# A change to a kernel

A Trainium2 kernel in raw Bass. Each change is traced through the code before it is run; then its result is given, and at the end why.

## The kernel

This version passes the check below. Parts that the changes do not touch are left out, as marked.

~~~python
from contextlib import ExitStack
import numpy as np
import concourse.bass as bass
from concourse import mybir
from concourse.alu_op_type import AluOpType as ALU
F32 = mybir.dt.float32
F32R = mybir.dt.float32r
ACT = mybir.ActivationFunctionType
AX_X = mybir.AxisListType.X
AX_XY = mybir.AxisListType.XY
P = 128
class Scope:
# ... lines 13 to 22 left out
    def sb(self, name, shape, dt=F32):
        return self.stack.enter_context(self.nc.sbuf_tensor(f"{self.name}_{name}", shape, dt))
    def ps(self, name, shape):
        return self.stack.enter_context(self.nc.psum_tensor(f"{self.name}_{name}", shape, F32))
    def sem(self, name):
        self.sems.append(self.nc.alloc_semaphore(f"{self.name}_{name}"))
        return self.sems[-1]
# ... lines 30 to 33 left out
def product(nc, out, left, right, first, last):
    nc.tensor.matmul(out, left[0], right[0], start=first, stop=False)
    nc.tensor.matmul(out, left[0], right[1], start=False, stop=False)
    return nc.tensor.matmul(out, left[1], right[0], start=False, stop=last)
# ... lines 38 to 41 left out
class Context:
    def __init__(self, nc, scope, ctx_t):
        self.nc, self.ctx_t = nc, ctx_t
        _, _, KC, self.S = ctx_t.shape
# ... lines 46 to 59 left out
    def split_first(self, pool):
        for part in (self.hi, self.lo):
            self.nc.gpsimd.memset(part[:, :, self.S:self.SE].bitcast(F32), 0.0).then_inc(self.pad_set, 1)
        pool.wait_ge(self.pad_set, 2)
        for t in range(len(self.TILES)):
# ... lines 65 to 68 left out
            self.nc.gpsimd.tensor_tensor(lo, src, hi.bitcast(F32), ALU.subtract).then_inc(self.lo_set, 1)
class EarlyWeights:
    def __init__(self, nc, scope, wk, wv):
        self.nc, self.wk, self.wv = nc, wk, wv
        _, _, KC, D = wk.shape
# ... lines 74 to 95 left out
class OutputInputs:
    def __init__(self, scope, context, early, o_dram, wo):
        B, _, _, GL = o_dram.shape
        G, H = wo.shape[2:]
# ... lines 100 to 109 left out
def cross_attention(nc, context, early, following, wk, wv, bk, bv, ident, ones, q_dram, o_dram):
    B, _, KC, S = context.ctx_t.shape
    NKV = wk.shape[0]
    D = wk.shape[3]
# ... lines 114 to 116 left out
    NC = -(-S // P)
# ... lines 118 to 142 left out
    with Scope(nc, "xa") as sc:
# ... lines 144 to 149 left out
        v_hi, v_lo = sc.sb("v_hi", [P, NC, 2 * D], F32R), sc.sb("v_lo", [P, NC, 2 * D], F32R)
# ... lines 151 to 242 left out
        def _(pool):
# ... lines 244 to 261 left out
            def split_ctx(b, n):
                for t, (c, w) in enumerate(TILES):
# ... lines 264 to 270 left out
                    nc.gpsimd.tensor_tensor(lo, raw, hi.bitcast(F32), ALU.subtract).then_inc(ctx_lo_set, 1)
            def low(b, j, start=0):
                for p in range(start, NP):
                    pool.wait_ge(hi_set, unit(b, j) * NP + p + 1)
                    nc.gpsimd.tensor_tensor(by_chunk(pt_lo, p), scored(j, p).rearrange("p g q c -> p g c q"),
                                            by_chunk(pt_hi, p).bitcast(F32), ALU.subtract).then_inc(lo_set, 1)
            def sum_low(b, j):
                pool.wait_ge(sum_hi_set, unit(b, j) + 1)
                nc.gpsimd.tensor_tensor(sum_lo[:, :], sums[:, 1, :], sum_hi[:, :].bitcast(F32),
                                        ALU.subtract).then_inc(sum_lo_set, 1)
# ... lines 281 to 403 left out
        def _(act):
# ... lines 405 to 410 left out
            def value_tile(b, j, g):
# ... lines 412 to 415 left out
                nc.scalar.activation(v_hi[0:r, 2 * g:2 * g + m, :],
                                     kv_ps[0:r, n % 2, 0:m * 2 * D].rearrange("p (c d) -> p c d", c=m),
                                     ACT.Copy).then_inc(kv_hi, 1)
            def copies(b, j, start, until):
                for g in range(start, until):
# ... lines 421 to 423 left out
                    nc.scalar.activation(st[0:r, j % 2, g, :, 0:m].rearrange("p q c -> p c q"),
                                         s_ps[0:r, g % NSLOT, 0:m * NQ].rearrange("p (c q) -> p c q", c=m),
                                         ACT.Copy).then_inc(s_free, 1)
# ... lines 427 to 435 left out
            def high(b, j, p):
                act.wait_ge(exp_set, unit(b, j) * NP + p + 1)
                act.wait_ge(o_full, unit(b, j) + 1)
                nc.scalar.activation(by_chunk(pt_hi, p), scored(j, p).rearrange("p g q c -> p g c q"),
                                     ACT.Copy).then_inc(hi_set, 1)
            def sum_high(b, j):
# ... lines 442 to 445 left out
                nc.scalar.activation(sum_hi[:, :], sums[:, 1, :], ACT.Copy).then_inc(sum_hi_set, 1)
# ... lines 447 to 509 left out
        def _(dve):
            def key_tile(b, j, t):
# ... lines 512 to 514 left out
                nc.vector.scalar_tensor_tensor(
                    out=k_lo[:, c:c + w], in0=kv_ps[:, n % 2, 0:w], scalar=bk_sb[:, j % NKV:j % NKV + 1],
                    in1=k_hi[:, c:c + w].bitcast(F32), op0=ALU.add, op1=ALU.subtract).then_inc(kv_free, 1)
            def value_tile(b, j, g):
# ... lines 519 to 522 left out
                nc.vector.tensor_tensor(v_lo[0:r, 2 * g:2 * g + m, :],
                                        kv_ps[0:r, n % 2, 0:m * 2 * D].rearrange("p (c d) -> p c d", c=m),
                                        v_hi[0:r, 2 * g:2 * g + m, :].bitcast(F32),
                                        ALU.subtract).then_inc(kv_free, 1)
# ... lines 527 to 572 left out
            def low(b, j, p):
                dve.wait_ge(hi_set, unit(b, j) * NP + p + 1)
                nc.vector.tensor_tensor(by_chunk(pt_lo, p), scored(j, p).rearrange("p g q c -> p g c q"),
                                        by_chunk(pt_hi, p).bitcast(F32), ALU.subtract).then_inc(lo_dve, 1)
# ... lines 577 to 640 left out
    def __init__(self, eng, sem, start=0):
        self.eng, self.sem, self.count = eng, sem, start
# ... lines 643 to 646 left out
def layernorm_transposed(nc, name, x_sb, xt_hi, xt_lo, ident, load=None, prepare=None, eps=1e-5, batches=None):
    _, RT, H = x_sb.shape
    KC = H // P
    with Scope(nc, name) as sc:
# ... lines 651 to 678 left out
        def _(dve):
            step = Chain(dve, own)
            nc.vector.memset(eps_sb[:, :], eps).then_inc(eps_set, 1)
            def inverse(r):
# ... lines 683 to 685 left out
                nc.vector.tensor_scalar(xn[:, r, :], x_sb[:, r, :], mv[:, r, 0:1], rstd[:, r:r + 1],
                                        ALU.subtract, ALU.mult).then_inc(xn_set, 1)
# ... lines 688 to 697 left out
        def _(act):
# ... lines 699 to 703 left out
            for r in range(RT):
                act.wait_ge(t_full, r + 1)
                nc.scalar.activation(rows(xt_hi, r), bank(r), ACT.Copy).then_inc(hi_set, 1)
# ... lines 707 to 713 left out
class RowNorm:
    def __init__(self, nc, scope, x_sb, xt_hi, xt_lo, ident, t_ps, eps=1e-5):
        self.nc, self.x_sb, self.xt_hi, self.xt_lo, self.ident, self.t_ps, self.eps = (
            nc, x_sb, xt_hi, xt_lo, ident, t_ps, eps)
        _, RT, H = x_sb.shape
        self.RT, self.KC = RT, H // P
# ... lines 720 to 737 left out
    def scaled(self, dve, r):
# ... lines 739 to 741 left out
        self.nc.vector.tensor_scalar(self.xn[:, r, :], self.x_sb[:, r, :], self.mv[:, r, 0:1], self.rstd[:, r:r + 1],
                                     ALU.subtract, ALU.mult).then_inc(self.xn_set, 1)
# ... lines 744 to 754 left out
    def high(self, act, r):
        act.wait_ge(self.turned, r + 1)
        self.nc.scalar.activation(self.rows(self.xt_hi, r), self.bank(r), ACT.Copy).then_inc(self.xt_hi_set, 1)
# ... lines 758 to 767 left out
def queries(nc, x_sb, ident, xt_hi, xt_lo, wq, bq, q_dram, context, early):
    NKV, _, KC, GD = wq.shape
    D = P
    G = GD // D
    B = q_dram.shape[0]
    R = xt_hi.shape[2]
    with Scope(nc, "q") as sc:
# ... lines 775 to 820 left out
        def _(act):
# ... lines 822 to 824 left out
            def weights(j0, i):
                act.wait_ge(w_in[i], (j0 + 2) * 8)
                act.wait_ge(q_full, (j0 + i + 1) * G)
                nc.scalar.activation(w_hi[:, i], raw[:, i], ACT.Copy).then_inc(w_hi_set, 1)
# ... lines 829 to 836 left out
        def _(dve):
            def low(n, i):
                dve.wait_ge(w_hi_set, n + 1)
                nc.vector.tensor_tensor(w_lo[:, i], raw[:, i], w_hi[:, i].bitcast(F32),
                                        ALU.subtract).then_inc(w_lo_set, 1)
# ... lines 842 to 860 left out
def attention_output(nc, x_sb, early, o_dram, wo, bo):
    B, NKV, D, GL = o_dram.shape
    G, H = wo.shape[2:]
    L = GL // G
    RT = B * L // P
    with Scope(nc, "wo") as sc:
# ... lines 867 to 883 left out
        def _(sp):
            sp.dma_start(bo_sb[:, :], bo.rearrange("(a n) -> a n", a=1).broadcast_to([P, H])).then_inc(bias_in, 16)
# ... lines 886 to 896 left out
        def _(act):
            with act.Fori(0, NKV // 2) as h:
                j0 = 2 * h
                for i in range(2):
                    act.wait_ge(a_in[i], (h + 1) * IN[i])
                    act.wait_ge(used, j0 + i + 1)
                    for g in range(G):
                        nc.scalar.activation(heads(o_hi, i)[:, g], spread(i)[:, g], ACT.Copy)
                        nc.scalar.activation(w_hi[:, i, g], weight(i, g), ACT.Copy).then_inc(hi_set, 1)
        @block.vector
        def _(dve):
            dve.sem_inc(lo_set, 2 * G)
            with dve.Fori(0, NKV // 2) as h:
                j0 = 2 * h
                for i in range(2):
                    for g in range(G):
# ... lines 913 to 915 left out
                        nc.vector.tensor_tensor(w_lo[:, i, g], weight(i, g), w_hi[:, i, g].bitcast(F32),
                                                ALU.subtract).then_inc(lo_set, 1)
# ... lines 918 to 925 left out
        def _(pe):
            pe.sem_inc(used, 2)
            def pair(j0, first, last):
                for i in range(2):
                    for g in range(G):
                        pe.wait_ge(lo_set, (j0 + i + 2) * G + g + 1)
                        for r in range(RT):
                            rs = slice(r * P, (r + 1) * P)
# ... lines 934 to 945 left out
def mamba_project(nc, x_sb, ident, xt_hi, xt_lo, w_in, conv_w, conv_b, w_x, u_sb, gate_sb, ssm_sb, B):
    DC, _, _, KC, _ = w_in.shape
    K = conv_w.shape[2]
    N = w_x.shape[2]
    R = xt_hi.shape[2]
    RT = R // P
    L = R // B
    with Scope(nc, "mp") as sc:
# ... lines 954 to 990 left out
        def _(pe):
            def ssm(c):
# ... lines 993 to 995 left out
                for r in range(RT):
                    rs = slice(r * P, (r + 1) * P)
# ... lines 998 to 1000 left out
            for c in range(DC):
                pe.wait_ge(w_lo_set, c + 1)
                for part in range(2):
                    if c >= 2:
                        pe.wait_ge((x_read, gate_read)[part], c - 1)
# ... lines 1006 to 1015 left out
        def _(act):
            def weights(c):
# ... lines 1018 to 1020 left out
                nc.scalar.activation(w_hi[:, c % 2], raw[:, c % 2], ACT.Copy).then_inc(w_hi_set, 1)
            def silu(c):
# ... lines 1023 to 1028 left out
                nc.scalar.activation(u_hi[:, c % 2], u_sb[:, c, :], ACT.Copy).then_inc(u_hi_set, 1)
            act.wait_ge(pad_set, 1)
            for c in range(DC):
# ... lines 1032 to 1036 left out
                nc.scalar.activation(xpad[:, c % 2, :, K - 1:], xg_ps[:, 2 * (c % 2), :].rearrange("p (b l) -> p b l", b=B),
                                     ACT.Copy).then_inc(x_read, 1)
# ... lines 1039 to 1044 left out
        def _(dve):
            step = Chain(dve, conv)
            def u_low(c):
                dve.wait_ge(u_hi_set, c + 1)
                nc.vector.tensor_tensor(u_lo[:, c % 2], u_sb[:, c, :], u_hi[:, c % 2].bitcast(F32),
                                        ALU.subtract).then_inc(u_lo_set, 1)
            dve.wait_ge(small_in, 48)
            for c in range(DC + 1):
                if 0 < c < DC:
                    dve.wait_ge(w_hi_set, c + 1)
                    nc.vector.tensor_tensor(w_lo[:, c % 2], raw[:, c % 2], w_hi[:, c % 2].bitcast(F32),
                                            ALU.subtract).then_inc(w_lo_set, 1)
# ... lines 1057 to 1084 left out
def mamba_parameters(nc, ssm_sb, u_sb, w_dt, b_dt, a_log, d_skip, ident, b_all, b_diag, c_all, dt_sb, dtu, a_sb, dk, work,
                     bc_dram, b_in, c_in, eps=1e-6):
    _, RT, N = ssm_sb.shape
    NS, DC, R = c_all.shape[1], dt_sb.shape[1], dt_sb.shape[2]
    RANK = N - 2 * NS
    HN = NS // len(b_in)
    with Scope(nc, "mr") as sc:
# ... lines 1092 to 1110 left out
        def _(sp):
# ... lines 1112 to 1119 left out
            for h in range(NS // HN):
                for at, (t, sem) in enumerate(((b_all, b_in), (c_all, c_in))):
# ... lines 1122 to 1128 left out
        def _(pool):
# ... lines 1130 to 1132 left out
            nc.gpsimd.tensor_tensor(wd_lo[:, :], wd_raw[0:RANK, :], wd_hi[0:RANK, :].bitcast(F32),
                                    ALU.subtract).then_inc(wd_set, 1)
# ... lines 1135 to 1146 left out
        def _(dve):
# ... lines 1148 to 1155 left out
            for i, (a, n) in enumerate(segments):
                for to in ((0, RANK) if i == 0 else (RANK + a,)):
                    nc.vector.tensor_tensor(nrm[:, :, to:to + n], ssm_sb[:, :, a:a + n],
                                            ms[:, :, i:i + 1].broadcast_to([P, RT, n]), ALU.mult).then_inc(nrm_set, 1)
# ... lines 1160 to 1162 left out
            nc.vector.tensor_tensor(n_both[RANK:2 * RANK, :], t_ps[RANK:2 * RANK, :], n_both[RANK:2 * RANK, :].bitcast(F32),
                                    ALU.subtract).then_inc(n_lo_set, 1)
# ... lines 1165 to 1189 left out
        def _(act):
# ... lines 1191 to 1193 left out
            nc.scalar.activation(n_both[:, :], t_ps[0:2 * RANK, :], ACT.Copy).then_inc(n_hi_set, 1)
# ... lines 1195 to 1206 left out
def mamba_scan(nc, u_sb, gate_sb, b_all, b_diag, c_all, b_in, c_in, dt_sb, dtu, a_sb, dk, d_bu, h_c, w_out, wo_raw, ident):
    DC, R = dt_sb.shape[1:]
    NS = c_all.shape[1]
    RT = b_diag.shape[2]
    DB, HN, B, L = d_bu.shape[1:]
    NH = NS // HN
# ... lines 1213 to 1228 left out
    with Scope(nc, "ms") as sc:
# ... lines 1230 to 1233 left out
        next_in, zero_set, dtu_set, da_set, dbu_set, dbu_full, h_set, hc_dve, hc_pool, y_full, y_out, y_set = (
            sc.sem(n) for n in ("next_in", "zero_set", "dtu_set", "da_set", "dbu_set", "dbu_full", "h_set",
# ... lines 1236 to 1255 left out
        def _(act):
# ... lines 1257 to 1271 left out
            def keep_turned(c):
# ... lines 1273 to 1275 left out
                nc.scalar.activation(dtu_t[:, c % 2], y_ps[:, c % 2, :].rearrange("p (r d) -> p r d", r=RT),
                                     ACT.Copy).then_inc(dtu_t_set, 1)
            act.wait_ge(zero_set, 1)
# ... lines 1279 to 1288 left out
        def _(pool):
# ... lines 1290 to 1303 left out
            nc.gpsimd.memset(zero[:, :, :, :], 0.0).then_inc(zero_set, 1)
# ... lines 1305 to 1403 left out
def mamba_output(nc, x_sb, y_sb, raw, following):
    DC, R = y_sb.shape[1:]
    H = raw.shape[2]
    RT = R // P
    with Scope(nc, "mo") as sc:
# ... lines 1409 to 1418 left out
        def _(act):
            for c in range(DC):
                nc.scalar.activation(y_hi[:, c, :], y_sb[:, c, :], ACT.Copy).then_inc(hi_set, 1)
                nc.scalar.activation(w_hi[:, c, :], raw[:, c, :], ACT.Copy).then_inc(hi_set, 1)
        @block.vector
        def _(dve):
            for c in range(DC):
                dve.wait_ge(hi_set, 2 * c + 2)
                nc.vector.tensor_tensor(y_lo[:, c, :], y_sb[:, c, :], y_hi[:, c, :].bitcast(F32), ALU.subtract)
                nc.vector.tensor_tensor(w_lo[:, c, :], raw[:, c, :], w_hi[:, c, :].bitcast(F32),
                                        ALU.subtract).then_inc(lo_set, 1)
# ... lines 1430 to 1434 left out
        def _(pe):
            for c in range(DC):
                pe.wait_ge(lo_set, c + 1)
                for r in range(RT):
                    rs = slice(r * P, (r + 1) * P)
# ... lines 1440 to 1443 left out
def mamba(nc, x_sb, ident, B, w_in, conv_w, conv_b, w_x, w_dt, b_dt, a_log, d_skip, w_out,
          following):
    RT = x_sb.shape[1]
    H = x_sb.shape[2]
    R = RT * P
    DC = w_in.shape[0]
    NS = a_log.shape[2]
    with Scope(nc, "mamba") as sc:
        u_sb, gate_sb = sc.sb("u", [P, DC, R]), sc.sb("gate", [P, DC, R])
        wo_raw = sc.sb("wo_raw", [P, DC, H])
        with Scope(nc, "mamba_a") as sc1:
            ssm_sb = sc1.sb("ssm", [P, RT, w_x.shape[2]])
            with Scope(nc, "mamba_x") as sc2:
                xt_hi, xt_lo = sc2.sb("xt_hi", [P, H // P, R], F32R), sc2.sb("xt_lo", [P, H // P, R], F32R)
# ... lines 1458 to 1474 left out
class TernaryWeights:
    def __init__(self, nc, scope, w, bias):
        self.nc, self.w, self.bias = nc, w, bias
        KC, H = w.shape[1:]
        self.tern_r = scope.sb("tern_r", [P, KC, H], F32R)
        self.tot, self.scale = scope.sb("tot", [P, 2]), scope.sb("scale", [P, 1])
        self.part, self.few = scope.sb("part", [P, 2]), scope.sb("few", [P, 1])
# ... lines 1482 to 1487 left out
    def make(self, dve):
        nc, raw, neg, tern, part = self.nc, self.raw, self.neg, self.tern, self.part
# ... lines 1490 to 1500 left out
    def totals(self, pe, bank, ones):
        pe.wait_ge(self.part_set, 1)
        self.nc.tensor.matmul(bank[:, 0:2], ones[:, :], self.part[:, :], start=True, stop=True).then_inc(self.tot_full, 1)
# ... lines 1504 to 1512 left out
def ternary_linear(nc, x_sb, xt_hi, xt_lo, weights, ones):
    KC, H = weights.w.shape[1:]
    R = xt_hi.shape[2]
    RT = R // P
    with Scope(nc, "tl") as sc:
# ... lines 1518 to 1538 left out
        def _(pe):
            weights.totals(pe, tot_ps, ones)
            for r in range(RT):
                rs = slice(r * P, (r + 1) * P)
# ... lines 1543 to 1547 left out
def context_attention(nc, x_sb, xt, ctx, ident):
    B, S, H = ctx.shape
    KC, L = xt.shape[1], xt.shape[4]
    BR = P // L
    SE = S + S % 2
    NC = -(-S // P)
# ... lines 1554 to 1569 left out
        for part in range(len(PARTS)):
# ... lines 1571 to 1581 left out
    with Scope(nc, "ca") as sc:
# ... lines 1583 to 1637 left out
        def _(pool):
            def low(b, g):
# ... lines 1640 to 1642 left out
                nc.gpsimd.tensor_tensor(n_lo[0:r, a:z, :], nat[0:r, b % 2, a:z, :],
                                        n_hi[0:r, a:z, :].bitcast(F32), ALU.subtract).then_inc(lo_set, 1)
# ... lines 1645 to 1652 left out
        def _(pe):
# ... lines 1654 to 1663 left out
            def score_part(b, t, part):
                c, w = TILES[t]
                if part == 0:
# ... lines 1667 to 1669 left out
                for k in range(KC)[PARTS[part]]:
# ... lines 1671 to 1679 left out
                if part == len(PARTS) - 1:
# ... lines 1681 to 1703 left out
            def step(b, has1, has2):
# ... lines 1705 to 1707 left out
                if has1:
                    for kind, at, part in SCORES:
                        if kind == "s":
                            score_part(b + 1, at, part)
# ... lines 1712 to 1746 left out
        def _(act):
            def high(b, c):
                r = rows(c)
                act.wait_ge(t_full, b * NC + c + 1)
                nc.scalar.activation(t_hi[:, :, c * P:c * P + r], transposed(c, r), ACT.Copy).then_inc(t_hi_set, 1)
            def natural(b, g):
                hi, src = natural_high(act, b, g)
                nc.scalar.activation(hi, src, ACT.Copy).then_inc(hi_act, 1)
            def step(b, has1, has2):
# ... lines 1756 to 1758 left out
                if has1:
                    for kind, at, part in SCORES:
# ... lines 1761 to 1776 left out
                if has1:
                    for g, a, z, r, last in pt_parts():
                        act.wait_ge(pt_full, (b + 1) * NB + g + 1)
                        nc.scalar.activation(pt[0:r, a:z, 0, :], bank(g, a, z, r), ACT.Copy).then_inc(pt_hi_set, 1)
# ... lines 1781 to 1785 left out
        def _(dve):
            parts = list(pt_parts())
            def low(b, c):
                r = rows(c)
                dve.wait_ge(t_hi_set, b * NC + c + 1)
                nc.vector.tensor_tensor(t_lo[:, :, c * P:c * P + r], transposed(c, r),
                                        t_hi[:, :, c * P:c * P + r].bitcast(F32), ALU.subtract).then_inc(t_free, 1)
            def natural_low(b, g):
# ... lines 1794 to 1798 left out
                nc.vector.tensor_tensor(n_lo[0:r, a:z, :], nat[0:r, b % 2, a:z, :],
                                        n_hi[0:r, a:z, :].bitcast(F32), ALU.subtract).then_inc(lo_last, 1)
# ... lines 1801 to 1808 left out
            def inverse(b):
                p, _ = place(b)
                dve.wait_ge(exp_set, b + 1)
                nc.vector.reciprocal(rden[p, b % BR:b % BR + 1], den[:, :]).then_inc(rden_set, 1)
            def residual(b):
# ... lines 1814 to 1816 left out
                for part in range(2):
                    if part:
                        dve.wait_ge(x_part, b + 1)
                    end = nc.vector.scalar_tensor_tensor(
                        out=x_sb[p, r, :], in0=c_ps[part * L:(part + 1) * L, :], scalar=rden[p, b % BR:b % BR + 1],
                        in1=x_sb[p, r, :], op0=ALU.mult, op1=ALU.add)
                    end.then_inc(c_free if part else x_part, 1)
            def step(b, has1, has2):
# ... lines 1825 to 1828 left out
                if has1:
                    for kind, at, part in SCORES:
                        if kind == "t":
                            low(n, at)
                        elif part == len(PARTS) - 1:
# ... lines 1834 to 1847 left out
                if has1:
                    for at, (g, a, z, r, last) in enumerate(parts):
                        dve.wait_ge(pt_hi_set, n * len(parts) + at + (1 if last else 2))
                        ins = nc.vector.tensor_tensor(pt[0:r, a:z, 1, :], bank(g, a, z, r),
                                                      pt[0:r, a:z, 0, :].bitcast(F32), ALU.subtract)
# ... lines 1853 to 1861 left out
class OctonionWeights:
    def __init__(self, nc, scope, given):
# ... lines 1864 to 1867 left out
        KC = given["sign_in"].shape[1]
        self.O, self.D8, self.KC, self.MAIN = O, D8, KC, given["w_down"].shape[0]
# ... lines 1870 to 1878 left out
        self.part, self.tot = scope.sb("part", [P, 4]), scope.sb("tot", [P, 4])
        self.scale, self.half, self.nhalf = (scope.sb(n, [P, 3]) for n in ("scale", "half", "nhalf"))
        self.w_in = [scope.sem(f"w_in{i}") for i in range(4)]
        self.sign_in_set, self.zero_set, self.part_set, self.tot_full, self.own, self.own_up, \
            self.own_down, self.up_tern, self.gate_tern, self.late_set, self.left_set, self.down_tern, self.down_set = (
            scope.sem(n) for n in ("sign_in_set", "zero_set", "part_set", "tot_full", "own", "own_up",
# ... lines 1885 to 1898 left out
    def zero(self, eng):
        eng.memset(self.rest[:, :, :, :], 0.0).then_inc(self.zero_set, 1)
    def load(self, sp):
# ... lines 1902 to 1908 left out
        sp.wait_ge(self.zero_set, 1)
# ... lines 1910 to 1912 left out
    def magnitude(self, act, spare, i):
# ... lines 1914 to 1920 left out
        self.nc.scalar.activation(spare[:, 0:w.shape[1]], w, ACT.Abs,
                                  accum_out=self.part[:, i:i + 1]).then_inc(self.part_set, 1)
    def totals(self, pe, bank, ones):
        pe.wait_ge(self.part_set, 4)
        self.nc.tensor.matmul(bank[:, 0:4], ones[:, :], self.part[:, :], start=True, stop=True).then_inc(self.tot_full, 1)
# ... lines 1926 to 1938 left out
    def ternary(self, step, w, spare, at):
        w = w.rearrange("p k o -> p (k o)")
        step(self.nc.vector.scalar_tensor_tensor(out=w, in0=w, scalar=self.half[:, at:at + 1], in1=spare[:, 0:w.shape[1]],
                                                 op0=ALU.is_gt, op1=ALU.subtract))
    def permuted(self, eng, out, src, sign, mask):
        n = out.shape[2]
        if mask == 0:
            return eng.tensor_tensor(out, src, sign.unsqueeze(2).broadcast_to([out.shape[0], 8, n]), ALU.mult)
# ... lines 1947 to 1949 left out
        for v in range(8):
# ... lines 1951 to 1953 left out
            to = (slice(None), *(x if b else slice(None) for x, b in zip(v, bits)))
            frm = (slice(None), *(1 - x if b else slice(None) for x, b in zip(v, bits)))
            sg = g[to]
            end = eng.tensor_tensor(o[to], s[frm], sg.unsqueeze(len(sg.shape)).broadcast_to([*sg.shape, n]), ALU.mult)
# ... lines 1958 to 1967 left out
    def spread_block(self, i, c):
        for kc in range(self.KC):
            end = self.nc.scalar.activation(self.main(i)[:, kc, c], self.raw[i][:, c ^ (2 * kc), 0:self.MAIN], ACT.Copy,
# ... lines 1971 to 1979 left out
def self_attention(nc, x_sb, xt_hi, xt_lo, w_qkv, w_o, rotary, head_mask, causal, ident, ones, B, NH, weights):
    RT, H = x_sb.shape[1:]
    KC = H // P
    R = RT * P
    L = R // B
    BR = P // L
    HD = H // NH
    HC = P // HD
    HP = P // L
    SCALE = float(HD) ** -0.5
    with Scope(nc, "sa") as top:
        qz_hi, qz_lo = (t[:, 0:RT * KC * BR * P].rearrange("p (r k b c) -> p r k b c", r=RT, k=KC, b=BR)
                        for t in weights.tern)
        kt_hi, kt_lo = (top.sb(n, [P, RT, KC, P], F32R) for n in ("kt_hi", "kt_lo"))
        v_hi, v_lo = (top.sb(n, [P, B, H], F32R) for n in ("v_hi", "v_lo"))
        hm, cm = top.sb("hm", [P, HC]), top.sb("cm", [P, L])
        with Scope(nc, "sa1") as sc:
            raw = sc.sb("raw", [P, 2, KC, H])
            w_hi, w_lo = sc.sb("w_hi", [P, 3, KC, H], F32R), sc.sb("w_lo", [P, 3, KC, H], F32R)
            rot = sc.sb("rot", [P, 3])
            w_in = [sc.sem(f"w_in{i}") for i in range(3)]
# ... lines 2001 to 2007 stand in the diff
                sp.dma_start(rot[:, :], rotary).then_inc(small_in, 16)
                sp.dma_start(hm[:, :], head_mask).then_inc(small_in, 16)
                sp.dma_start(cm[:, :], causal).then_inc(small_in, 16)
            def prepare(pool):
# ... lines 2012 to 2018 stand in the diff
            v_ps = sc.ps("v_ps", [P, 2, 512])
# ... lines 2020 to 2027 stand in the diff
                sp.dma_start(raw[:, 0], w_qkv[2]).then_inc(w_in[2], 16)
            @block.gpsimd
            def _(pool):
                nc.gpsimd.memset(qz_hi[:, :, :, :, :].bitcast(F32), 0.0).then_inc(zero_set, 1)
# ... lines 2032 to 2044 stand in the diff
                    pe.wait_ge(r_set, 2 * n + 2)
                    if n >= 2:
                        pe.wait_ge(t_free, n - 1)
                    for k in range(KC):
                        end = nc.tensor.transpose(t_ps[:, n % 2, k * P:(k + 1) * P], r_sb[:, n % 2, k * P:(k + 1) * P],
                                                  ident[:, :])
                    end.then_inc(t_full, 1)
                for n, (i, r) in enumerate(units):
                    pe.wait_ge(w_lo_set, i + 1)
                    if n >= 2:
                        pe.wait_ge(r_set, 2 * n - 2)
                    for k in range(KC):
                        rs = slice(r * P, (r + 1) * P)
                        end = product(nc, p_ps[:, n % 2, :], (xt_hi[:, k, rs], xt_lo[:, k, rs]),
                                      (w_hi[:, i, k, :], w_lo[:, i, k, :]), k == 0, k == KC - 1)
                    end.then_inc(p_full, 1)
                    if n > 0:
# ... lines 2062 to 2074 stand in the diff
                i, r = units[n]
                if i:
                    return [(kt_hi[:, r], kt_lo[:, r], bank.rearrange("p (k c) -> p k c", k=KC))]
                v = bank.rearrange("p (k b l) -> p b k l", k=KC, b=BR)
                return [(qz_hi[:, r, :, b, b * L:(b + 1) * L], qz_lo[:, r, :, b, b * L:(b + 1) * L], v[:, b])
                        for b in range(BR)]
            @block.scalar
            def _(act):
                for i in range(1, 3):
                    act.wait_ge(w_in[i], 16)
                    nc.scalar.activation(w_hi[:, i], raw[:, i % 2], ACT.Copy).then_inc(w_hi_set, 1)
                act.wait_ge(small_in, 48)
                act.wait_ge(zero_set, 2)
                def high(n):
                    act.wait_ge(t_full, n + 1)
                    for hi, _, src in turned(n, t_ps[:, n % 2, :]):
                        end = nc.scalar.activation(hi, src, ACT.Copy)
                    end.then_inc(t_hi_set, 1)
                for n in range(len(units)):
                    act.wait_ge(p_full, n + 1)
                    if n >= 2:
                        act.wait_ge(r_set, 2 * n - 2)
                    nc.scalar.activation(a_sb[:, n % 2, :], p_ps[:, n % 2, :], ACT.Copy,
                                         scale=rot[:, 0:1]).then_inc(a_set, 1)
                    if n > 0:
# ... lines 2100 to 2109 stand in the diff
                for i in range(1, 3):
                    dve.wait_ge(w_hi_set, i + 1)
                    nc.vector.tensor_tensor(w_lo[:, i], raw[:, i % 2], w_hi[:, i].bitcast(F32),
                                            ALU.subtract).then_inc(w_lo_set, 1)
                dve.wait_ge(small_in, 48)
                def low_part(n):
                    dve.wait_ge(t_hi_set, n + 1)
                    for hi, lo, src in turned(n, t_ps[:, n % 2, :]):
                        end = nc.vector.tensor_tensor(lo, src, hi.bitcast(F32), ALU.subtract)
                    end.then_inc(t_free, 1)
                for n in range(len(units)):
                    src = p_ps[:, n % 2, :].rearrange("p (m e) -> p e m", e=2)
                    a = a_sb[:, n % 2, :].rearrange("p (m e) -> p e m", e=2)
                    out = r_sb[:, n % 2, :].rearrange("p (m e) -> p e m", e=2)
                    dve.wait_ge(a_set, n + 1)
                    if n >= 2:
                        dve.wait_ge(t_full, n - 1)
                    nc.vector.scalar_tensor_tensor(out=out[:, 0], in0=src[:, 1], scalar=rot[:, 2:3], in1=a[:, 0],
                                                   op0=ALU.mult, op1=ALU.add).then_inc(r_set, 1)
                    nc.vector.scalar_tensor_tensor(out=out[:, 1], in0=src[:, 0], scalar=rot[:, 1:2], in1=a[:, 1],
                                                   op0=ALU.mult, op1=ALU.add).then_inc(r_set, 1)
# ... lines 2131 to 2141 stand in the diff
        wo_hi, wo_lo = top.sb("wo_hi", [P, KC, H], F32R), top.sb("wo_lo", [P, KC, H], F32R)
        with Scope(nc, "sa2") as sc:
            kb_hi, kb_lo = (sc.sb(n, [P, 2, BR, HC, L], F32R) for n in ("kb_hi", "kb_lo"))
            NS = 3
            s_sb = sc.sb("s_sb", [P, NS, HC, L])
            nmx, sm, rs_ = sc.sb("nmx", [P, 2, HC]), sc.sb("sm", [P, 2, HC]), sc.sb("rs", [P, 2, HC])
            pt_hi, pt_lo = (sc.sb(n, [P, 2, HC // HP, P], F32R) for n in ("pt_hi", "pt_lo"))
            s_ps = sc.ps("s_ps", [P, 2, 512])
            t_ps = sc.ps("t_ps", [P, 2, 512])
            o_ps = sc.ps("o_ps", [L, 2, BR, 512])
            kb_hi_set, kb_lo_set, s_full, s_read, d_set, e_set, r_set, p_set, t_full, t_hi_set, t_lo_set = (
# ... lines 2153 to 2160 left out
            def wide(t):
                return t.unsqueeze(2).broadcast_to([P, HC, L])
            def blocks(eng, out, kt, n, sem):
                r, c = units[n]
                for b in range(BR):
                    end = eng.tensor_tensor(out[:, n % 2, b], kt[:, r, c, b * L:(b + 1) * L].bitcast(F32).unsqueeze(1)
                                            .broadcast_to([P, HC, L]), wide(hm[:, :]), ALU.mult)
# ... lines 2168 to 2173 left out
            def _(pool):
                blocks(nc.gpsimd, kb_hi, kt_hi, 0, kb_hi_set)
                weights.zero(nc.gpsimd)
                for n in range(NU + 1):
# ... lines 2178 to 2186 left out
                    if 2 <= n < 2 + KC:
                        k = n - 2
                        pool.wait_ge(wo_hi_set, 1)
                        nc.gpsimd.tensor_tensor(wo_lo[:, k, :], wo_raw[:, k, :], wo_hi[:, k, :].bitcast(F32),
                                                ALU.subtract).then_inc(wo_lo_set, 1)
            @block.tensor
            def _(pe):
                def scores(n):
# ... lines 2195 to 2199 left out
                    for b in range(BR):
                        end = product(nc, s_ps[:, n % 2, :], (qz_hi[:, r, c, b, :], qz_lo[:, r, c, b, :]),
                                      (kb_hi[:, n % 2, b].rearrange("p h l -> p (h l)"),
                                       kb_lo[:, n % 2, b].rearrange("p h l -> p (h l)")), b == 0, b == BR - 1)
                    end.then_inc(s_full, 1)
                def attend(n):
# ... lines 2206 to 2209 left out
                    for i in range(HC // HP):
                        end = nc.tensor.transpose(t_ps[:, n % 2, i * P:(i + 1) * P],
                                                  s_sb[:, n % NS, i * HP:(i + 1) * HP, :].rearrange("p h l -> p (h l)"),
                                                  ident[:, :])
                    end.then_inc(t_full, 1)
                def values(n):
# ... lines 2216 to 2219 left out
                    for b in range(BR):
                        for i in range(HC // HP):
                            cs = slice(c * P + i * HP * HD, c * P + (i + 1) * HP * HD)
                            ls = slice(b * L, (b + 1) * L)
                            end = product(nc, o_ps[:, r % 2, b, cs], (pt_hi[:, n % 2, i, ls], pt_lo[:, n % 2, i, ls]),
                                          (v_hi[:, r * BR + b, cs], v_lo[:, r * BR + b, cs]), True, True)
# ... lines 2226 to 2237 left out
            def high(act, n):
# ... lines 2239 to 2241 left out
                nc.scalar.activation(pt_hi[:, n % 2].rearrange("p i c -> p (i c)"), t_ps[:, n % 2, :],
                                     ACT.Copy).then_inc(t_hi_set, 1)
            @block.scalar
            def _(act):
                act.wait_ge(wo_in, 16)
                nc.scalar.activation(wo_hi[:, :, :], wo_raw[:, :, :], ACT.Copy).then_inc(wo_hi_set, 1)
# ... lines 2248 to 2261 left out
            def _(dve):
                def softmax(n):
# ... lines 2264 to 2267 left out
                    ins = nc.vector.scalar_tensor_tensor(
                        out=s, in0=s_ps[:, n % 2, :].rearrange("p (h l) -> p h l", h=HC), scalar=SCALE,
                        in1=cm[:, :].unsqueeze(1).broadcast_to([P, HC, L]), op0=ALU.mult, op1=ALU.add)
# ... lines 2271 to 2276 left out
                def low(n):
                    dve.wait_ge(t_hi_set, n + 1)
                    nc.vector.tensor_tensor(pt_lo[:, n % 2].rearrange("p i c -> p (i c)"), t_ps[:, n % 2, :],
                                            pt_hi[:, n % 2].rearrange("p i c -> p (i c)").bitcast(F32),
                                            ALU.subtract).then_inc(t_lo_set, 1)
                def output(r):
                    dve.wait_ge(o_full, (r + 1) * KC)
                    nc.vector.tensor_copy(o_sb[:, r * BR:(r + 1) * BR, :], o_ps[:, r % 2]).then_inc(o_free, 1)
# ... lines 2285 to 2300 left out
        with Scope(nc, "sa3") as sc:
# ... lines 2302 to 2306 left out
            norm = RowNorm(nc, sc, x_sb, xt_hi, xt_lo, ident, t_ps)
# ... lines 2308 to 2315 left out
            def _(pe):
                def project(r):
                    pe.wait_ge(lo_set, r + 1)
                    rs = slice(r * P, (r + 1) * P)
                    for k in range(KC):
                        end = product(nc, ps[:, r, :], (ot_hi[:, k, rs], ot_lo[:, k, rs]),
                                      (wo_hi[:, k, :], wo_lo[:, k, :]), k == 0, k == KC - 1)
                    end.then_inc(done, 1)
                for r in range(RT):
                    for k in range(KC):
                        for b in range(BR):
                            o = k * P + b * L
                            end = nc.tensor.transpose(t_ps[:, r, o:o + L], o_sb[:, r * BR + b, k * P:(k + 1) * P],
# ... lines 2329 to 2337 left out
            def _(act):
                for r in range(RT):
                    act.wait_ge(t_full, r + 1)
                    nc.scalar.activation(ot_hi[:, :, r * P:(r + 1) * P], t_ps[:, r, :].rearrange("p (k c) -> p k c", k=KC),
                                         ACT.Copy).then_inc(hi_set, 1)
# ... lines 2343 to 2357 left out
            def _(dve):
                step = Chain(dve, weights.own_up)
                def low(r):
                    dve.wait_ge(hi_set, r + 1)
                    rs = slice(r * P, (r + 1) * P)
                    nc.vector.tensor_tensor(ot_lo[:, :, rs], t_ps[:, r, :].rearrange("p (k c) -> p k c", k=KC),
                                            ot_hi[:, :, rs].bitcast(F32), ALU.subtract).then_inc(lo_set, 1)
# ... lines 2365 to 2390 left out
def octonion_ffn(nc, x_sb, xt_hi, xt_lo, weights):
    RT, H = x_sb.shape[1:]
    KC, FC, width, scale = weights.KC, weights.FC, weights.width, weights.scale
    R = RT * P
    with Scope(nc, "fo") as sc:
# ... lines 2396 to 2408 left out
        def _(pe):
            def down(c):
# ... lines 2411 to 2413 left out
                for r in range(RT):
                    rs = slice(r * P, (r + 1) * P)
                    t = tern_d[0:w, c].rearrange("p k o -> p (k o)")
                    nc.tensor.matmul(ps[:, r, :], h_hi[0:w, c % 2, rs], t, start=c == 0, stop=False)
                    end = nc.tensor.matmul(ps[:, r, :], h_lo[0:w, c % 2, rs], t, start=False, stop=c == FC - 1)
# ... lines 2419 to 2422 left out
            for c in range(FC):
                w = width(c)
                for i in range(2):
                    if c >= 2:
                        pe.wait_ge((g_set, u_read)[i], c - 1)
                    for k in range(KC):
# ... lines 2429 to 2434 left out
                        nc.tensor.matmul(o, t, xt_hi[:, k, :], start=k == 0, stop=False)
                        end = nc.tensor.matmul(o, t, xt_lo[:, k, :], start=False, stop=k == KC - 1)
# ... lines 2437 to 2442 left out
        def _(act):
            def high(c):
# ... lines 2445 to 2448 left out
                nc.scalar.activation(h_hi[0:w, c % 2, :], h_sb[0:w, c % 2, :], ACT.Copy).then_inc(h_hi_set, 1)
# ... lines 2450 to 2462 left out
        def _(dve):
            step = Chain(dve, weights.own_down)
            rest = weights.rest[:, :, :, :].rearrange("p c k o -> p (c k) o")
            for part in (weights.down[:, :, :], rest):
                weights.below(step, part, spare, 2)
                weights.ternary(step, part, spare, 2)
                dve.sem_inc(weights.down_tern, 1)
            def low(c):
                w = width(c)
                dve.wait_ge(h_hi_set, c + 1)
                nc.vector.tensor_tensor(h_lo[0:w, c % 2, :], h_sb[0:w, c % 2, :], h_hi[0:w, c % 2, :].bitcast(F32),
                                        ALU.subtract).then_inc(h_lo_set, 1)
# ... lines 2475 to 2492 left out
def attention_constants(L, HD):
    step = np.arange(P) % L
    angle = step.astype(np.float32)
    return {
        "rotary": np.stack([np.cos(angle), np.sin(angle), -np.sin(angle)], 1),
        "head_mask": (np.arange(P)[:, None] // HD == np.arange(P // HD)).astype(np.float32),
# ... lines 2499 to 2510 left out
def perceiver(nc, x, ctx, ctx_t, identity, xa, ma, fl, sa, of, out):
    B = ctx.shape[0]
    _, RT, H = x.shape
    R = RT * P
# ... lines 2515 to 2518 left out
    with Scope(nc, "all") as sc:
# ... lines 2520 to 2530 left out
        def normalised(name, stage, plain=True):
            with Scope(nc, name) as s:
                xt_hi, xt_lo = s.sb("xt_hi", [P, H // P, R], F32R), s.sb("xt_lo", [P, H // P, R], F32R)
# ... lines 2534 to 2561 left out
def kernel(**inputs):
# ... lines 2563 to 2567 left out
    def rows(w, shape=None):
# ... lines 2569 to 2571 left out
    B, L, H = i["x"].shape
    S = i["ctx_4096"].shape[1]
    NKV, D, NH = 8, 128, 32
# ... lines 2575 to 2647 left out
~~~

## The check

Each version is built for the chip and then run in the instruction-level simulator with its race detector on. The run must end, and the outputs must be finite and agree with the reference within bounds. A version can fail by a data race, a semaphore race, a deadlock, NaN or inf, wrong values, a read of memory that it has not written, or a refusal by the build. The simulator fills memory that was never written with NaN and refuses most reads of bytes that still belong to an earlier tile.

## Change 1, to the kernel above

~~~diff
--- before.py
+++ after.py
@@ -2001,7 +2001,7 @@
             small_in, w_hi_set, w_lo_set, p_full, a_set, r_set, zero_set, t_full, t_hi_set, t_free = (
                 sc.sem(n) for n in ("small_in", "w_hi_set", "w_lo_set", "p_full", "a_set", "r_set",
                                     "zero_set", "t_full", "t_hi_set", "t_free"))
-            xd_set, v_full, v_hi_set, v_free = (sc.sem(n) for n in ("xd_set", "v_full", "v_hi_set", "v_free"))
+            v_full, v_near_set, v_hi_set, v_free = (sc.sem(n) for n in ("v_full", "v_near_set", "v_hi_set", "v_free"))
             def load(sp):
                 for i in range(2):
                     sp.dma_start(raw[:, i], w_qkv[i]).then_inc(w_in[i], 16)
@@ -2012,7 +2012,7 @@
                 pool.wait_ge(w_in[0], 16)
                 split_on_pool(nc, pool, w_hi[:, 0], w_lo[:, 0], raw[:, 0], w_hi_set, 1).then_inc(w_lo_set, 1)
             layernorm_transposed(nc, "sa_ln", x_sb, xt_hi, xt_lo, ident, load, prepare)
-            xd = sc.sb("xd", [P, 2, 2, KC, HP, L], F32R)
+            v_near = sc.sb("v_near", [P, 2, H], F32R)
             a_sb = sc.sb("a_sb", [P, 2, H])
             r_sb = sc.sb("r_sb", [P, 2, H])
             p_ps = sc.ps("p_ps", [P, 2, 512])
@@ -2020,8 +2020,8 @@
             t_ps = sc.ps("t_ps", [P, 2, 512])
             block = sc.block()
             units = [(i, r) for r in range(RT) for i in range(2)]
-            def of_part(t, h):
-                return t[h * L:(h + 1) * L].rearrange("p (m h d) -> p m h d", h=HP, d=HD)[:, :, h]
+            def of_heads(t, part, h):
+                return t[part * L:(part + 1) * L].rearrange("p (m h d) -> p m h d", h=HP, d=HD)[:, :, h]
             @block.sync
             def _(sp):
                 sp.wait_ge(w_lo_set, 1)
@@ -2032,13 +2032,6 @@
                 nc.gpsimd.memset(qz_lo[:, :, :, :, :].bitcast(F32), 0.0).then_inc(zero_set, 1)
                 nc.gpsimd.memset(v_hi[:, :, :].bitcast(F32), 0.0).then_inc(zero_set, 1)
                 nc.gpsimd.memset(v_lo[:, :, :].bitcast(F32), 0.0).then_inc(zero_set, 1)
-                for b in range(B):
-                    if b >= 2:
-                        pool.wait_ge(v_full, b - 1)
-                    for i, t in enumerate((xt_hi, xt_lo)):
-                        nc.gpsimd.tensor_scalar(xd[:, b % 2, i], t[:, :, b * L:(b + 1) * L].bitcast(F32).unsqueeze(2)
-                                                .broadcast_to([P, KC, HP, L]), 1.0, 1.0,
-                                                ALU.mult, ALU.mult).then_inc(xd_set, 1)
             @block.tensor
             def _(pe):
                 def transposes(n):
@@ -2062,13 +2055,12 @@
                         transposes(n - 1)
                 transposes(len(units) - 1)
                 pe.wait_ge(w_lo_set, 3)
-                for b in range(B):
-                    if b >= 2:
-                        pe.wait_ge(v_free, b - 1)
-                    pe.wait_ge(xd_set, 2 * b + 2)
+                for r in range(RT):
+                    if r >= 2:
+                        pe.wait_ge(v_free, r - 1)
                     for k in range(KC):
-                        rows = [xd[:, b % 2, i, k].rearrange("p h l -> p (h l)") for i in range(2)]
-                        end = product(nc, v_ps[:, b % 2, :], rows,
+                        rs = slice(r * P, (r + 1) * P)
+                        end = product(nc, v_ps[:, r % 2, :], (xt_hi[:, k, rs], xt_lo[:, k, rs]),
                                       (w_hi[:, 2, k, :], w_lo[:, 2, k, :]), k == 0, k == KC - 1)
                     end.then_inc(v_full, 1)
             def turned(n, bank):
@@ -2100,10 +2092,16 @@
                         high(n - 1)
                 high(len(units) - 1)
                 act.wait_ge(zero_set, 4)
-                for b in range(B):
-                    act.wait_ge(v_full, b + 1)
-                    for h in range(HP):
-                        end = nc.scalar.activation(of_part(v_hi[:, b, :], h), of_part(v_ps[:, b % 2, :], h), ACT.Copy)
+                for r in range(RT):
+                    act.wait_ge(v_full, r + 1)
+                    if r >= 2:
+                        act.wait_ge(v_free, r - 1)
+                    nc.scalar.activation(v_near[:, r % 2, :], v_ps[:, r % 2, :], ACT.Copy).then_inc(v_near_set, 1)
+                    act.wait_ge(v_near_set, r + 1)
+                    for b in range(BR):
+                        for h in range(HP):
+                            end = nc.scalar.activation(of_heads(v_hi[:, r * BR + b, :], h, h),
+                                                       of_heads(v_near[:, r % 2, :], b, h).bitcast(F32), ACT.Copy)
                     end.then_inc(v_hi_set, 1)
             @block.vector
             def _(dve):
@@ -2131,11 +2129,14 @@
                     if n > 0:
                         low_part(n - 1)
                 low_part(len(units) - 1)
-                for b in range(B):
-                    dve.wait_ge(v_hi_set, b + 1)
-                    for h in range(HP):
-                        end = nc.vector.tensor_tensor(of_part(v_lo[:, b, :], h), of_part(v_ps[:, b % 2, :], h),
-                                                      of_part(v_hi[:, b, :], h).bitcast(F32), ALU.subtract)
+                dve.wait_ge(zero_set, 4)
+                for r in range(RT):
+                    dve.wait_ge(v_near_set, r + 1)
+                    for b in range(BR):
+                        for h in range(HP):
+                            end = nc.vector.tensor_tensor(of_heads(v_lo[:, r * BR + b, :], h, h),
+                                                          of_heads(v_ps[:, r % 2, :], b, h),
+                                                          of_heads(v_near[:, r % 2, :], b, h).bitcast(F32), ALU.subtract)
                     end.then_inc(v_free, 1)
         o_sb = top.sb("o_sb", [L, B, H])
         weights.place(top)
~~~

### Trace

1. The hunks in order:
   - Names: `xd_set` goes and `v_near_set` comes. Four names stand on each side of the unpacking.
   - Buffer: `xd` [P,2,2,KC,HP,L] is replaced by `v_near` [P,2,H], F32R.
   - Helper: `of_part(t, h)` becomes `of_heads(t, part, h)`, so partition block and head parity are chosen separately.
   - Pool: the `xd` loop goes, with its `v_full` wait and its `xd_set` increments.
   - PE: the value product runs over `r` in RT instead of `b` in B, with `xt_hi`/`xt_lo` as stationary operands. The `xd_set` wait goes.
   - ACT: one copy of `v_ps` to `v_near`, a wait on its own semaphore, then BR*HP copies into `v_hi`.
   - DVE: a new `zero_set` wait, a wait on `v_near_set`, and `v_lo` from `v_ps - v_near`.

2. Sizes. `NH = 32`. The 512-wide banks and `t_ps[:, n % 2, k * P:(k + 1) * P]`, whose output feeds `p (k c)` views of whole 512-wide banks, give H = 512 and KC = 4. Then HD = 16 and HC = 8. In sa2, `s_ps` and `t_ps` take two banks each, and `o_ps [L, 2, BR, 512]` takes 2*BR banks. Eight banks exist, so BR is at most 2. The `part in range(2)` blocks of L rows in `residual` suggest L = 64. So L = 64 and BR = HP = 2. B is not printed, but B = RT*BR because R = B*L = RT*128.

3. Is the arithmetic still the right value matrix? Before, batch b filled all 128 rows as (h l), and block h was kept for heads of parity h. Now `v_ps[:, r % 2, :]` holds rows (b l) of row tile r. For r = 0, rows 0..63 are batch 0 and rows 64..127 are batch 1. The destination `of_heads(v_hi[:, r * BR + b, :], h, h)` covers rows h*64..h*64+63 and heads of parity h, as the old `of_part` did. The source `of_heads(v_near[:, r % 2, :], b, h)` covers rows of batch b with the same head parity. For b = 1, h = 0, source rows 64..127 go to rows 0..63 of `v_hi[:, 1, :]` in even-head columns: token l to row l. For b = 0, h = 1, rows 0..63 go to 64..127. The last pair writes batch (RT-1)*2+1 = B-1, in bounds. All B batches and both parities are covered, and the other half stays zero from the memsets.

4. Is the high/low split kept? `v_near` is the F32R copy of `v_ps`. `v_hi` copies it again into F32R, and a value already rounded to that format does not change. `v_lo` is `v_ps - v_near`, so `v_hi + v_lo` reproduces the product as before.

5. Are the shifted operands legal? ACT reads SBUF rows 64..127 and writes rows 0..63, 64 partitions each starting at 0 or 64. The Trainium skill ("SBUF — State Buffer", on operand partitions) describes an operand as its own start address with steps, and the instruction carries one shared channel count, so input and output may start apart. DVE does the same in `residual`, where `c_ps[part * L:(part + 1) * L, :]` meets `x_sb[p, r, :]`. The printed code gives no equally clear ACT precedent, so this remains the least proven operand.

6. Do the DVE inputs meet the quadrant rule? `in0` is in PSUM at b*64 and `in1` is `v_near` in SBUF at b*64. Only one input is in SBUF and both start at the same partition, so the two-SBUF-input hazard in the skill's VectorE page cannot form. Reading `v_hi` instead would have started `in1` at h*64. One PSUM input is also within the limit.

7. ACT read after write on `v_near`. FIFO issue is not completion, so is there a gap between the copy and the first `v_hi` activation? The copy carries `.then_inc(v_near_set, 1)` and the next line is `act.wait_ge(v_near_set, r + 1)`. At r = 0 the value goes 0 to 1 and the wait asks 1; at r = 1 it asks 2. ACT is the only incrementer, so no other increment can satisfy either waiter.

8. ACT against DVE on a PSUM bank. At r = 0, ACT reads bank 0 and DVE starts there only after `v_near_set` 1, on completion of that read. ACT then touches SBUF only until r = 1, which reads bank 1. At r = 2, ACT returns to bank 0 after `v_full` 3, which PE reaches only past `v_free` 1, and ACT itself waits `v_free` 1. No bank conflict arises.

9. PE against readers. If RT is 2, `r >= 2` never fires and banks 0 and 1 are each written once. For a larger RT, PE at r = 2 asks `v_free` 1, set by the last of DVE's four subtracts for r = 0. The ACT read of that bank preceded them through `v_near_set`. At r = 3 it asks 2, by the same chain.

10. Reuse of `v_near`. At r = 2 slot 0 is overwritten. DVE's reads are covered by `act.wait_ge(v_free, r - 1)`. ACT's own reads from r = 0 stand ahead of the r = 1 copy in ACT's strict FIFO, and that copy's completion was awaited through `v_near_set` 2.

11. Waits lost with the removed blocks. `xd_set` guarded only `xd`. `xt_hi` and `xt_lo` are read earlier by the same PE stream for `p_ps`, and pool no longer touches them. `w_hi[:, 2]` and `w_lo[:, 2]` are still behind `pe.wait_ge(w_lo_set, 3)`. DVE previously waited on `v_hi_set`, which implied ACT's `zero_set` 4. Could `v_lo` now be written under the memset? `dve.wait_ge(zero_set, 4)` is added, and four pool memsets give exactly 4. ACT keeps its own `zero_set` 4 wait before `v_hi`.

12. `v_hi_set` now has no printed waiter. Is the last `v_hi` write ordered before sa2's PE reads? The final `v_free` and `t_free` increments already had no waiter inside this block, and `v_lo` passed on that, so the handover lies at the block and scope end. Those lines are left out.

13. Deadlock check. Pool now runs straight through. PE's first two tiles need nothing from ACT's value loop; ACT r = 0 needs `v_full` 1, DVE r = 0 needs `v_near_set` 1, and `v_free` 1 then releases r = 2 on both PE and ACT. No cycle.

14. Space and first writes. `xd` took 2*2*4*2*64*4 = 8192 B per partition and `v_near` takes 2*512*4 = 4096 B, so the scope shrinks. All 128 rows of a `v_near` slot are written before any read. PSUM is unchanged.

15. Weighing: values, bank order, zero ordering and semaphore counts all hold. The riskiest new access is ACT's read of `v_near` straight after writing it, closed by `act.wait_ge(v_near_set, r + 1)`. Residual doubt lies in the partition-shifted ACT copy and the unprinted block end. The forecast is that the version should pass.

Verdict before the run: it passes the check (chance of passing: 90 in 100).

### Result

The version passed the check. It also gave the right result on a Trainium2 chip.

## Why change 1 passed

A near version failed with a data race:

~~~text
PsumBankConflict: PSUM bank conflict (core 0): DVE READ(sa1_v_ps) and the earlier Activation READ(sa1_v_ps) both use PSUM bank 2, partitions 0-31, and nothing orders them: the earlier instruction is Activation instruction #2327 and engine DVE is only synchronized with Activation instructions through #2325.
Prior Instruction I-31193 : ACT Activation out=[dt.float32r@sa_v_hi_set+262160:[[4096, 64], [32, 16], [1, 16]]] in=[dt.float32@sa1_v_ps_set+16:[[1024, 64], [32, 16], [1, 16]], 0, 1, 0] func=ActivationFunctionType.Copy 
[cut]
~~~

From that version to this one:

~~~diff
--- before.py
+++ after.py
@@ -2058,5 +2058,4 @@
                 for r in range(RT):
                     if r >= 2:
-                        pe.wait_ge(v_hi_set, r - 1)
                         pe.wait_ge(v_free, r - 1)
                     for k in range(KC):
@@ -2099,8 +2098,9 @@
                         act.wait_ge(v_free, r - 1)
                     nc.scalar.activation(v_near[:, r % 2, :], v_ps[:, r % 2, :], ACT.Copy).then_inc(v_near_set, 1)
+                    act.wait_ge(v_near_set, r + 1)
                     for b in range(BR):
                         for h in range(HP):
                             end = nc.scalar.activation(of_heads(v_hi[:, r * BR + b, :], h, h),
-                                                       of_heads(v_ps[:, r % 2, :], b, h), ACT.Copy)
+                                                       of_heads(v_near[:, r % 2, :], b, h).bitcast(F32), ACT.Copy)
                     end.then_inc(v_hi_set, 1)
             @block.vector
~~~

The easiest place to break is `v_ps`, which both ACT and DVE read. `v_near_set` rises when ACT's whole-bank copy into `v_near` completes. DVE then starts its subtracts, reading `of_heads(v_ps[:, r % 2, :], b, h)`, while ACT goes on with the `v_hi` copies. In the near version those copies also read `v_ps`. The message names Activation #2327, with input at `sa1_v_ps` offset 16 and output at `v_hi` offset 262160 = 64*4096 + 16. That is r = 0, b = 0, h = 1. DVE was ordered only through #2325, likely the `v_near` copy just before the first `v_hi` copy.

Here the copies take `of_heads(v_near[:, r % 2, :], b, h).bitcast(F32)`. ACT's only `v_ps` read in the loop is therefore the one that `v_near_set` covers. The new source was just written by ACT itself, so `act.wait_ge(v_near_set, r + 1)` orders that read.

The message's strides give 4096/512 = 8 batches, so RT = 4 and slots are reused. PE's `v_free` wait suffices, because DVE's subtracts follow ACT's bank read. ACT's own `v_free` wait protects `v_near`.

The deciding rule, in the message and the PSUM skill page alike, is that two engines may not access one bank and quadrant unordered, read against read included.

The trace in hindsight. The forecast was right. Step 8 decided it: "ACT then touches SBUF only until r = 1" is exactly what the near version lacked. Steps 7 and 10 close the new `v_near` hazards, and step 9 the PE reuse. The message confirms step 2's L = 64, HD = 16 and H = 512, and gives B = 8 and RT = 4, so step 9's larger-RT branch is the one that runs. Step 12 rested on left-out lines for the hand-over after the block. The passing result settles that and step 5's doubt on the partition-shifted ACT copy for the simulator; the chip's right result agrees with both. Step 15 named the `v_near` read as riskiest, though the near run failed on the bank.

To carry over. When a producer's semaphore is moved forward to an earlier copy so that another engine starts sooner, list every later read the first engine still makes of the same PSUM bank. If those reads move to the fresh SBUF copy, check the same-engine wait on that copy's completion.
